# A change to a kernel

A Trainium2 kernel in raw Bass. Each change is traced through the code before it is run; then its result is given, and at the end why.

## The inputs

From the reference program:

~~~python
kernel_name = 'mk_decoder_preln_d1_seqx_r8_9d40ed'
~~~

The reference program's inputs, by name, type and shape:

~~~text
x: float32 [4, 512, 128]
ctx_1024: float32 [4, 77, 128]
L0_attn_w_norm_in: float32 [128]
L0_attn_conv_w: float32 [128, 4]
L0_attn_conv_b: float32 [128]
L0_attn_wq: float32 [128, 512]
L0_attn_wk: float32 [128, 512]
L0_attn_wv: float32 [128, 1024]
L0_attn_w_out: float32 [1024, 128]
L0_attn_w_spike: float32 [128, 512]
L0_attn_w_au: float32 [128, 64]
L0_attn_b_au: float32 [64]
L0_attn_w_ad: float32 [64, 512]
L0_attn_b_ad: float32 [512]
L0_attn_alpha_spike: float32 [1, 8, 64]
L0_attn_w_beta: float32 [128, 8]
L0_attn_b_beta: float32 [8]
L0_attn_beta_spike: float32 [1, 8, 64]
L0_attn_w_hn: float32 [8, 128]
L0_attn_w_u1: float32 [128, 64]
L0_attn_b_u1: float32 [64]
L0_attn_w_u2: float32 [64, 128]
L0_attn_b_u2: float32 [128]
L0_attn_w_ffn: float32 [128]
L0_attn_w_ff1: float32 [128, 512]
L0_attn_w_ff3: float32 [128, 512]
L0_attn_w_ff2: float32 [512, 128]
L0_xattn_Wq: float32 [128, 1024]
L0_xattn_bq: float32 [1024]
L0_xattn_Wk: float32 [128, 1024]
L0_xattn_bk: float32 [1024]
L0_xattn_Wv: float32 [128, 1024]
L0_xattn_bv: float32 [1024]
L0_xattn_Wo: float32 [1024, 128]
L0_xattn_bo: float32 [128]
L0_xattn_ln_gamma: float32 [128]
L0_xattn_ln_beta: float32 [128]
L0_ffn_k0: bool [256, 512]
L0_ffn_k1: bool [512, 512]
L0_ffn_k2: bool [512, 128]
L0_ffn_s0: float32 []
L0_ffn_s1: float32 []
L0_ffn_s2: float32 []
~~~

## The kernel

This version passes the check below. Parts that the changes do not touch are left out, as marked.

~~~python
from contextlib import ExitStack
import concourse.bass as bass
from concourse import mybir
P = 128
F32 = mybir.dt.float32
U32 = mybir.dt.uint32
U8 = mybir.dt.uint8
ACT = mybir.ActivationFunctionType
ALU = mybir.AluOpType
AX = mybir.AxisListType
VEC = {}
_at = 0
# ... lines 13 to 19 left out
def decoder_kernel(nc, x, ctx_in, vec_in, wq, wk, w_spike, wv, w_out, w_au, w_ad, w_beta, w_u1, w_u2,
                   w_ff1, w_ff3, w_ff2, Wq, Wk, Wv, Wo, k0, k1, k2, out):
    B, T, D = x.shape
    TOK = B * T
    NT = TOK // P
    DK, DV = 64, 128
    HP = wq.shape[1] // P
    C = 64
    NC = T // C
    LEVELS = 6
    R = w_au.shape[1]
    FT = w_ff1.shape[1] // P
# ... lines 32 to 34 left out
    CTX = B * S
    assert D == P and 2 * DK == P and DV == P and T == 512 and HP == 4 and XP == 8
    ctx = ExitStack()
    with ctx:
        def sb(name, shape, dt=F32):
            return ctx.enter_context(nc.sbuf_tensor(name, shape, dt))
        def sem(name):
            return ctx.enter_context(nc.semaphore(name))
        bank = [ctx.enter_context(nc.psum_tensor(f"bank{i}", [P, 512], F32)) for i in range(8)]
        qT = sb("qT", [P, HP, TOK])
        kT = sb("kT", [P, HP, TOK])
        gates = sb("gates", [P, 2, HP, TOK])
        aT, bT = gates[:, 0], gates[:, 1]
# ... lines 48 to 54 stand in the diff
        bdones = sb("bdones", [P, P])
# ... lines 56 to 62 stand in the diff
            n = 1
            for s in shape:
                n *= s
            flat = of[:, cursor[0]:cursor[0] + n]
            cursor[0] += n
            assert cursor[0] <= of.shape[1], cursor
            names = "abcd"[:len(shape)]
            if len(shape) == 1:
                return flat
            sizes = {c: s for c, s in zip(names[1:], shape[1:])}
            return flat.rearrange(f"p ({' '.join(names)}) -> p {' '.join(names)}", **sizes)
        def v(name, i=0, rows=P):
            return vec[0:rows, VEC[name][0] + i:VEC[name][0] + i + 1]
# ... lines 76 to 87 left out
        h0T = region([B, T + PAD])
# ... lines 89 to 92 left out
        conv = xn.rearrange("p n d -> p (n d)").rearrange("p (b t) -> p b t", b=B)
        sig = sqn.rearrange("p n d -> p (n d)").rearrange("p (b t) -> p b t", b=B)
        mom = sb("mom", [P, 6, NT])
        half = sb("half", [P, NT])
        w_loaded = sem("w_loaded")
        x_loaded = sem("x_loaded")
        consts = sem("consts")
        setup = sem("setup")
# ... lines 101 to 103 left out
        tr_mm = sem("tr_mm")
        tr_out = sem("tr_out")
# ... lines 106 to 112 stand in the diff
                sp.dma_start(xn, x.rearrange("b t d -> (b t) d").rearrange("(n p) d -> p n d", p=P))\
                    .then_inc(x_loaded, 16)
                sp.dma_start(vec[:, :], vec_in).then_inc(w_loaded, 16)
                for dst, src in ((wsp_sb, w_spike.rearrange("d (a n) -> d a n", a=HP)),
                                 (wq_sb, wq.rearrange("d (a n) -> d a n", a=HP)),
                                 (wk_sb, wk.rearrange("d (a n) -> d a n", a=HP)),
                                 (wau_sb, w_au), (wad_sb, w_ad.rearrange("d (a n) -> d a n", a=HP)),
                                 (wbeta_sb, w_beta),
# ... lines 121 to 127 stand in the diff
                gp.memset(h0T[:, :, 0:PAD], 0.0).then_inc(consts, 1)
                gp.memset(mean_w[:, :], 1.0 / D).then_inc(consts, 1)
                gp.memset(ident[:, :], 0.0).then_inc(consts, 1)
# ... lines 131 to 133 left out
                gp.affine_select(out=ident[:, :], in_=ident[:, :], compare_op=ALU.not_equal, fill=1.0,
                                 base=0, pattern=[[-1, P]], channel_multiplier=1).then_inc(consts, 1)
                def keep_block(t, step, n, width, size, done):
                    gp.affine_select(out=t, in_=t, compare_op=ALU.is_ge, fill=0.0, base=0,
                                     pattern=[[-step, n], [0, width]], channel_multiplier=1).then_inc(consts, 1)
                    gp.wait_ge(consts, done + 1)
                    gp.affine_select(out=t, in_=t, compare_op=ALU.is_ge, fill=0.0, base=size - 1,
                                     pattern=[[step, n], [0, width]], channel_multiplier=-1).then_inc(consts, 1)
                keep_block(bdones[:, :].rearrange("p (a t) -> p a t", a=2), C, 2, C, C, 7)
                done = 9
                for l in range(LEVELS):
                    L = 1 << l
                    late = mask[:, l, :].rearrange("p (j s t) -> p j s t", s=2, t=L)[:, :, 1, :]
                    gp.memset(late, 1.0).then_inc(consts, 1)
                    gp.wait_ge(consts, done + 1)
                    keep_block(late, 2 * L, P // (2 * L), L, L, done + 1)
                    done += 3
                for i, (src, dst) in enumerate(((1, 2), (3, 4))):
                    gp.wait_ge(vn, (4, 8)[i])
                    gp.tensor_tensor(mom[:, dst, :], mom[:, src, :], half[:, :], ALU.pow).then_inc(pn, 1)
            N_CONST = 9 + 3 * LEVELS
            @block.vector
            def _(ve):
                ve.wait_ge(x_loaded, 16)
                ve.tensor_reduce(mom[:, 0, :], xn, AX.X, ALU.add).then_inc(vn, 1)
                ve.wait_ge(vn, 1)
                ve.tensor_scalar(mom[:, 5, :], mom[:, 0, :], 1.0 / D, None, ALU.mult).then_inc(vn, 1)
                ve.wait_ge(vn, 2)
                ve.tensor_tensor(zn, xn, mom[:, 5, :].unsqueeze(2).broadcast_to([P, NT, D]),
                                 ALU.subtract).then_inc(vn, 1)
                ve.wait_ge(an, 1)
                ve.tensor_reduce(mom[:, 0, :], sqn, AX.X, ALU.add).then_inc(setup, 1)
                ve.wait_ge(setup, 1)
                ve.tensor_scalar(mom[:, 1, :], mom[:, 0, :], 1.0 / D, 1e-5, ALU.mult, ALU.add).then_inc(vn, 1)
                ve.wait_ge(pn, 1)
                ve.tensor_tensor(zn, zn, mom[:, 2, :].unsqueeze(2).broadcast_to([P, NT, D]),
# ... lines 170 to 173 left out
                ve.tensor_reduce(mom[:, 0, :], sqn, AX.X, ALU.add).then_inc(vn, 1)
                ve.wait_ge(vn, 7)
                ve.tensor_scalar(mom[:, 3, :], mom[:, 0, :], 1.0 / D, 1e-6, ALU.mult, ALU.add).then_inc(vn, 1)
                ve.wait_ge(pn, 2)
                ve.tensor_tensor(hn, zn, mom[:, 4, :].unsqueeze(2).broadcast_to([P, NT, D]),
                                 ALU.mult).then_inc(vn, 1)
                for n in range(NT // 4):
# ... lines 181 to 187 stand in the diff
                    ve.wait_ge(conv_ok, j)
                    ve.scalar_tensor_tensor(conv, h0T[:, :, j:j + T], v("conv_w", j), conv, ALU.mult, ALU.add)\
                        .then_inc(conv_ok, 1)
                for b in range(B):
                    ve.wait_ge(sig_ok, b + 1)
                    ve.tensor_tensor(hT[:, b * T:(b + 1) * T], conv[:, b], sig[:, b], ALU.mult).then_inc(h_ok, 1)
                ve.tensor_copy(wbeta_rep, wbeta_sb.rearrange("p (a b) -> p a b", b=2).unsqueeze(3)
                               .broadcast_to([P, HP, 2, DK])).then_inc(setup, 1)
# ... lines 196 to 209 stand in the diff
                    ac.activation(h0T[:, b, PAD:], bank[4 + b][:, :], ACT.Copy, scale=v("w_norm")).then_inc(tr_out, 1)
                ac.wait_ge(conv_ok, PAD + 1)
                for b in range(B):
                    ac.activation(sig[:, b], conv[:, b], ACT.Sigmoid).then_inc(sig_ok, 1)
            @block.tensor
            def _(pe):
                pe.wait_ge(consts, N_CONST)
                pe.wait_ge(x_loaded, 16)
                for k, (src, ready) in enumerate(((zn, 5), (hn, 9))):
                    pe.wait_ge(vn, ready)
                    for n in range(NT // 4):
                        for j in range(4):
                            last = pe.transpose(bank[4 * k + n][:, j * P:(j + 1) * P],
                                                src[:, 4 * n + j, :], ident[:, :])
# ... lines 224 to 226 left out
        with nc.Block() as block:
            @block.tensor
            def _(pe):
                with pe.Fori(0, B) as b:
                    for hp in range(HP):
                        pe.wait_ge(sd_ok, b * HP + hp)
                        pe.matmul(bank[hp][:, :], wsp_sb[:, hp, :], hT[:, bass.ds(b * T, T)],
                                  start=True, stop=True).then_inc(sd_mm, 1)
            @block.scalar
            def _(ac):
                with ac.Fori(0, B) as b:
                    for hp in range(HP):
                        ac.wait_ge(sd_mm, b * HP + hp + 1)
                        ac.mul(aT[:, hp, bass.ds(b * T, T)], bank[hp][:, :], 2.0).then_inc(sd_ok, 1)
# ... lines 241 to 251 left out
        STEPS = 64
# ... lines 253 to 261 left out
        with nc.Block() as block:
            @block.vector
            def _(ve):
                ve.memset(neg_mem, 0.0).then_inc(fired, 1)
                with ve.Fori(0, B) as b:
                    with ve.Fori(0, T // B // STEPS) as r:
                        done = (b * (T // B // STEPS) + r) * STEPS
                        for j in range(STEPS):
                            now = mem[:, :, bass.ds(done + j, 1)].squeeze(2)
                            ve.wait_ge(fired, done + j + 1)
                            ve.scalar_tensor_tensor(now, neg_mem, -0.9, now, ALU.mult, ALU.add).then_inc(charged, 1)
                            ve.wait_ge(charged, done + j + 1)
# ... lines 274 to 283 left out
            def _(pe):
                pe.wait_ge(mconst, 6)
                with pe.Fori(0, B) as b:
                    tok = bass.ds(b * T, T)
                    pe.wait_ge(au_ok, b)
                    pe.matmul(bank[7][0:R, :], wau_sb[:, :], hT[:, tok], start=True, stop=True).then_inc(au_mm, 1)
# ... lines 290 to 306 left out
            def _(ac):
                with ac.Fori(0, B) as b:
                    tok = bass.ds(b * T, T)
                    ac.wait_ge(au_mm, b + 1)
                    ac.activation(au_sig, bank[7][0:R, :], ACT.Sigmoid, bias=v("b_au", 0, R)).then_inc(au_sg, 1)
                    for j in range(NQK):
                        ac.wait_ge(qk_mm, b * NQK + j + 1)
                        ac.copy(qk_dst(j, tok), bank[j % 4][:, :]).then_inc(raw_ok, 1)
# ... lines 315 to 319 left out
                    for j in range(NQK):
                        ac.wait_ge(bc_mm, b * NQK + j + 1)
                        ac.wait_ge(qk_ok, b * NQK + j - 1) if j >= 2 else ac.wait_ge(qk_ok, b * NQK)
                        ac.copy(inv_bc[:, j % 2, :], bank[5 + j % 2][:, :]).then_inc(bc_ok, 1)
            @block.gpsimd
            def _(gp):
# ... lines 326 to 331 left out
                for par in range(2):
                    gp.wait_ge(mconst, 3 + par)
# ... lines 334 to 337 left out
                gp.sem_inc(mconst, 1)
                with gp.Fori(0, B) as b:
                    tok = bass.ds(b * T, T)
# ... lines 341 to 359 left out
        with nc.Block() as block:
            @block.tensor
            def _(pe):
                with pe.Fori(0, B) as b:
                    tok = bass.ds(b * T, T)
# ... lines 365 to 377 left out
            def _(ve):
                with ve.Fori(0, B) as b:
                    tok = bass.ds(b * T, T)
                    for g in range(NG):
                        n, s = b * NG + g, g % 2
                        ve.wait_ge(beta_mm, n - 1) if g >= 2 else ve.wait_ge(beta_mm, b * NG)
                        ve.tensor_scalar(spk[:, s, :], aT[:, g, tok], 1.0, None, ALU.is_gt).then_inc(spk_ok, 1)
# ... lines 385 to 391 left out
                        ve.scalar_tensor_tensor(aT[:, g, tok], bank[4 * s + 1][:, :], 0.0, al0[:, s, :],
                                                ALU.is_equal, ALU.max).then_inc(alpha_ok, 1)
                        ve.wait_ge(be0_ok, n + 1)
                        ve.scalar_tensor_tensor(bT[:, g, tok], bank[4 * s + 1][:, :], 0.0, be0[:, s, :],
                                                ALU.is_gt, ALU.mult).then_inc(beta_ok, 1)
            @block.scalar
            def _(ac):
                with ac.Fori(0, B) as b:
# ... lines 400 to 405 left out
                        ac.activation(be0[:, s, :], bank[4 * s + 2][:, :], ACT.Sigmoid, bias=v("b_beta", g))\
                            .then_inc(be0_ok, 1)
# ... lines 408 to 414 stand in the diff
        NE = LEVELS
# ... lines 416 to 432 stand in the diff
        zeroed = sem("zeroed")
        kq_ok = sem("kq_ok")
        ks_ok = sem("ks_ok")
        tot_ok = sem("tot_ok")
        lvl_mm = sem("lvl_mm")
        diag_mm = sem("diag_mm")
        e_ok = sem("e_ok")
        aq_ok = sem("aq_ok")
# ... lines 441 to 444 left out
        z_ok = sem("z_ok")
        dxy_mm = sem("dxy_mm")
        hc_ok = sem("hc_ok")
        kpn_ok = sem("kpn_ok")
        qpb_ok = sem("qpb_ok")
        ksn_mm = sem("ksn_mm")
        ksn_ok = sem("ksn_ok")
# ... lines 452 to 459 left out
        s_mm = sem("s_mm")
        s_ok = sem("s_ok")
        on_ok = sem("on_ok")
        dec_ok = sem("dec_ok")
# ... lines 464 to 473 stand in the diff
            def __init__(self, c, b):
                self.it, self.b, self.slot = c * B + b, b, b % 2
                self.tok = bass.ds(b * T + c * C, C) if not isinstance(c, int) else \
                    slice(b * T + c * C, b * T + c * C + C)
        def rounds(eng, body, finish=None):
# ... lines 479 to 484 stand in the diff
            with eng.Fori(1, NC - 1) as c:
                chunk(c, False, False)
            chunk(NC - 1, False, True)
            if finish:
                finish(Round(NC - 1, B - 1))
        psLv = [t[:, :].rearrange("p (a x t) -> p a x t", a=HP, x=2) for t in psL]
        with nc.Block() as block:
            @block.gpsimd
            def _(gp):
                for t in (state, KS, KPn, QPb):
                    gp.memset(t, 0.0).then_inc(zeroed, 1)
# ... lines 496 to 553 stand in the diff
                                                by.unsqueeze(3).broadcast_to([P, HP, C // (2 * L), L]), ALU.mult)
                    last.then_inc(kq_ok, 1)
                    AQ = AQ2[:, n.slot]
                    mk = mask[:, l, :].rearrange("p (x t) -> p x t", x=2).unsqueeze(1)
                    if l == 0:
                        ve.wait_ge(diag_mm, n.it + 1)
                        ve.tensor_tensor(AQ, psZ[1][:, 0:HP * C].rearrange("p (a t) -> p a t", a=HP)
                                         .unsqueeze(2).broadcast_to([P, HP, 2, C]),
                                         ident[:, :].rearrange("p (x t) -> p x t", x=2).unsqueeze(1)
                                         .broadcast_to([P, HP, 2, C]), ALU.mult).then_inc(aq_ok, 1)
                    ve.wait_ge(aq_ok, n.it * NKQ + l + 1)
                    if l == 0:
                        ve.wait_ge(yt_mm, n.it * G)
                    elif isinstance(n.it, int) and n.it == 0:
                        pass
                    else:
                        ve.wait_ge(z_mm, (n.it - 1) * G * NINV + G * l)
                    ve.tensor_tensor(E[:, l].rearrange("p a (x t) -> p a x t", x=2),
                                     psLv[l % 2][:, :, 0, :].unsqueeze(2).broadcast_to([P, HP, 2, C]),
                                     mk.broadcast_to([P, HP, 2, C]), ALU.mult).then_inc(e_ok, 1)
                    ve.copy_predicated(AQ, mk.broadcast_to([P, HP, 2, C]).bitcast(U32),
                                       psLv[l % 2][:, :, 1, :].unsqueeze(2).broadcast_to([P, HP, 2, C])).then_inc(aq_ok, 1)
                def double(n, l):
                    for g in range(G):
                        ve.wait_ge(dxy_mm, n.it * G * NINV + G * (l - 1) + g + 1)
                        k = 2 if l < NINV else 1
                        ps = psXY[g][:, 0:k * GP * P].rearrange("p (x h t) -> p x h t", x=k, h=GP)
                        ve.tensor_tensor(XY[:, g, 0:k], XY[:, g, 0:k], ps, ALU.subtract).then_inc(xy_ok, 1)
                def normalise(n):
                    ve.wait_ge(rr_ok, n.it + 1)
                    ve.tensor_tensor(On, psO[:, :].rearrange("p (a n) -> p a n", a=HP),
                                     ms[:, 1, :].unsqueeze(2).broadcast_to([P, HP, DV]), ALU.mult).then_inc(on_ok, 1)
                def body(cur, nxt, prev):
# ... lines 587 to 589 left out
                    ve.wait_ge(e_ok, it * LEVELS + 1)
# ... lines 591 to 597 left out
                    if nxt:
                        ve.wait_ge(x_init, it + 1)
                        level(nxt, 0)
                    for g in range(G):
                        ve.wait_ge(yt_mm, it * G + g + 1)
                        ve.tensor_tensor(XY[:, g, 1], ident[:, :].unsqueeze(1).broadcast_to([P, GP, P]),
                                         psXY[g][:, GP * P:].rearrange("p (h t) -> p h t", h=GP),
                                         ALU.subtract).then_inc(xy_ok, 1)
                    for l in range(1, LEVELS):
                        if nxt:
                            level(nxt, l)
                        double(cur, l)
                    ve.wait_ge(dec_ok, it + 1)
                    for hp in range(HP):
                        ve.wait_ge(s_mm, it + 1)
                        ve.scalar_tensor_tensor(state[:, cur.b, hp, :], state[:, cur.b, hp, :],
                                                decay[:, cur.slot, hp:hp + 1], psR[:, hp * DV:(hp + 1) * DV],
                                                ALU.mult, ALU.add).then_inc(s_ok, 1)
                first = Round(0, 0)
                prefixes(first)
                for l in range(LEVELS):
                    level(first, l)
                rounds(ve, body, normalise)
            @block.tensor
            def _(pe):
                pe.wait_ge(zeroed, 6)
                def level(n, l):
# ... lines 625 to 632 stand in the diff
                    if not (isinstance(n.it, int) and n.it <= 2):
                        pe.wait_ge(yout_ok, (n.it - 2) * 2)
                    for hp in range(HP):
                        last = pe.matmul(psZ[1][:, hp * C:(hp + 1) * C], flat(KS, hp), qT[:, hp, n.tok],
                                         start=True, stop=True)
                    last.then_inc(diag_mm, 1)
                def double(n, l):
                    it = n.it
                    for g in range(G):
                        pe.wait_ge(e_ok, it * LEVELS + l + 1)
# ... lines 643 to 651 stand in the diff
                        last.then_inc(z_mm, 1)
                    for g in range(G):
                        pe.wait_ge(z_ok, it * G * NINV + G * (l - 1) + g + 1)
                        for h in range(GP):
                            last = pe.matmul(psXY[g][:, h * P:(h + 1) * P], Z[:, g, h, :],
                                             XY[:, g, 0, h, :], start=True, stop=True)
                            if l < NINV:
                                last = pe.matmul(psXY[g][:, (GP + h) * P:(GP + h + 1) * P], XY[:, g, 0, h, :],
                                                 Z[:, g, h, :], start=True, stop=True)
# ... lines 661 to 669 stand in the diff
                    for hp in range(HP):
                        last = pe.transpose(psZ[1][:, hp * P:(hp + 1) * P], On[:, hp, :], ident[:, :])
# ... lines 672 to 678 stand in the diff
                    pe.wait_ge(e_ok, it * LEVELS + 1)
                    pe.wait_ge(xy_ok, it * G * LEVELS)
                    for g in range(G):
                        for h in range(GP):
                            last = pe.matmul(psXY[g][:, (GP + h) * P:(GP + h + 1) * P], E[:, 0, g * GP + h, :],
                                             ident[:, :], start=True, stop=True)
                        last.then_inc(yt_mm, 1)
# ... lines 686 to 692 stand in the diff
                        if nxt:
                            level(nxt, l + 1)
                    pe.wait_ge(hc_ok, it + 1)
                    pe.wait_ge(s_ok, it * HP)
                    for par in range(2):
                        pe.matmul(psR[C * par:C * par + C, :], hc, wv_sb[:, :, par, :], start=True, stop=False,
                                  skip_group_check=True)
                    pe.wait_ge(kpn_ok, it * 2 + 2)
                    for hp in range(HP):
# ... lines 702 to 707 stand in the diff
                    for hp in range(HP):
                        pe.matmul(psO[:, hp * DV:(hp + 1) * DV], flat(QPb, hp), state[:, cur.b, hp, :],
                                  start=hp == 0, stop=False, skip_group_check=True)
                    pe.wait_ge(res_ok, it + 1)
                    pe.wait_ge(xy_ok, (it + 1) * G * LEVELS)
                    for hp in range(HP):
                        last = pe.matmul(psR[:, hp * DV:(hp + 1) * DV], XY[:, hp // GP, 0, hp % GP, :], res[:, hp, :],
                                         start=True, stop=True)
                    last.then_inc(u_mm, 1)
                    pe.wait_ge(aq_ok, (it + 1) * NKQ)
                    pe.wait_ge(u_ok, it + 1)
                    for hp in range(HP):
                        last = pe.matmul(psO[:, hp * DV:(hp + 1) * DV], flat(AQ2[:, cur.slot], hp), U[:, hp, :],
                                         start=False, stop=True, skip_group_check=True)
# ... lines 722 to 732 stand in the diff
                for l in range(1, LEVELS):
                    level(first, l)
                turn_ks(first)
                rounds(pe, body, turn_out)
            @block.scalar
            def _(ac):
                ac.wait_ge(zeroed, 6)
                def copy_z(n, l):
                    for g in range(G):
                        ac.wait_ge(z_mm, n.it * G * NINV + G * (l - 1) + g + 1)
                        ac.wait_ge(dxy_mm, n.it * G * NINV + G * (l - 2) + g + 1) if l >= 2 else \
                            ac.wait_ge(dxy_mm, n.it * G * NINV)
                        ac.copy(Z[:, g], psZ[g][:, 0:GP * P].rearrange("p (h t) -> p h t", h=GP)).then_inc(z_ok, 1)
                def spread_kq(n):
                    ac.wait_ge(kq_ok, (n.it + 1) * NKQ)
                    ac.wait_ge(o_mm, n.it)
# ... lines 749 to 759 stand in the diff
                        ac.copy(dst[:, :, n.tok], psZ[1][:, :].rearrange("p (a x t) -> p a x t", a=HP, x=2)[:, :, par, :])\
                            .then_inc(yout_ok, 1)
                def body(cur, nxt, prev):
                    it = cur.it
                    ac.copy(hc, hT[:, cur.tok]).then_inc(hc_ok, 1)
                    if prev:
                        keep_out(prev)
                    for l in range(1, NINV):
                        copy_z(cur, l)
                    ac.wait_ge(res_mm, it + 1)
# ... lines 770 to 775 stand in the diff
                    if nxt:
                        spread_kq(nxt)
                    ac.wait_ge(o_mm, it + 1)
                    ac.wait_ge(rr_ok, it)
                    for hp in range(HP):
# ... lines 781 to 788 stand in the diff
        late = gates[:, :, :, :].rearrange("p g a t -> p (g a t)")
# ... lines 790 to 792 left out
        wff1_sb = late_region([FT * P])
        wff3_sb = late_region([FT * P])
        wff2_sb = late_region([FT, D])
# ... lines 796 to 798 left out
        Wo_sb = late_region([XP, D])
# ... lines 800 to 803 left out
        w2_sb = late_region([F2, D])
        k0_sb = late_region([2 * N0 // 4]).bitcast(U8).rearrange("p (a n) -> p a n", a=2)
        k1_sb = late_region([F2 * k1.shape[1] // 4]).bitcast(U8).rearrange("p (a n) -> p a n", a=F2)
        k2_sb = late_region([F2 * D // 4]).bitcast(U8).rearrange("p (a n) -> p a n", a=F2)
# ... lines 808 to 813 stand in the diff
        KB = region([XP, 2, S])
# ... lines 815 to 822 left out
        x_nat = region([T // P, D])
        s0x2 = region([1])
        s1x2 = region([1])
        epsr, epsl = 1e-6, 1e-5
# ... lines 827 to 832 stand in the diff
        row_done = sem("row_done")
# ... lines 834 to 846 left out
        h1_mm, h1_ok, h2_mm, h2_ok = sem("h1_mm"), sem("h1_ok"), sem("h2_mm"), sem("h2_ok")
# ... lines 848 to 859 stand in the diff
                                 (Wo_sb, Wo.rearrange("(a p) d -> p a d", p=P)),
# ... lines 861 to 863 left out
                    sp.dma_start(dst, src).then_inc(tw, 16)
                out_v = out.rearrange("b t d -> (b t) d").rearrange("(b n p) d -> b p n d", p=P, n=NTB)
                x_v = x.rearrange("b t d -> (b t) d").rearrange("(b n p) d -> b p n d", p=P, n=NTB)
                sp.dma_start(x_nat, x_v[0]).then_inc(x_in, 16)
                with sp.Fori(0, B) as b:
                    sp.wait_ge(x1_ok, b + 1)
                    nxt_row = (b + 1) % B
                    sp.dma_start(x_nat, x_v[bass.ds(nxt_row, 1)].squeeze(0)).then_inc(x_in, 16)
                    sp.wait_ge(row_done, b + 1)
                    sp.dma_start(out_v[bass.ds(b, 1)].squeeze(0), m[6].rearrange("p (n d) -> p n d", n=NTB))\
                        .then_inc(stored, 16)
                sp.wait_ge(stored, 16 * B)
            @block.gpsimd
            def _(gp):
                gp.memset(KB, 0.0).then_inc(kb_zero, 1)
                gp.wait_ge(tw, TW_SIGN)
# ... lines 880 to 886 left out
                with gp.Fori(0, B) as b:
                    for n in range(NTB):
                        i = b * NTB + n
                        gp.wait_ge(inv_ok, i + 1)
                        gp.tensor_tensor(PR, PR, smx[:, 2, :].unsqueeze(2).broadcast_to([P, XH, S]), ALU.mult)\
                            .then_inc(pr_ok, 1)
            @block.tensor
            def _(pe):
                pe.wait_ge(ctx_ld, 16)
                for j in range(B):
                    last = pe.transpose(bank[0][:, j * S:(j + 1) * S], ctx_sb[:, j, :], ident[0:S, 0:S])
# ... lines 898 to 902 left out
                def mean(src, centred):
                    pe.matmul(bank[2][:, :], mean_w[:, :], src, start=True, stop=True).then_inc(centred, 1)
                with pe.Fori(0, B) as b:
# ... lines 906 to 911 stand in the diff
                    last.then_inc(at_mm, 1)
# ... lines 913 to 915 left out
                    pe.wait_ge(tw, TW_FF)
                    pe.wait_ge(n_out, b * NORMS + 1)
                    for f in range(FT):
                        if f >= 2:
                            pe.wait_ge(ff_ok, b * FT + f - 1)
                        for j, w in enumerate((wff1_sb, wff3_sb)):
# ... lines 922 to 929 left out
                    for n in range(NTB):
                        last = pe.matmul(bank[0][:, n * P:(n + 1) * P], x_nat[:, n, :], ident[:, :],
# ... lines 932 to 936 left out
                    pe.wait_ge(tw, TW_V)
# ... lines 938 to 963 left out
                    for n in range(NTB):
# ... lines 965 to 980 left out
                        for h in range(XH):
                            a, par = h // 2, h % 2
# ... lines 983 to 1015 left out
            def _(ac):
                ac.wait_ge(ctx_mm, 1)
                ac.copy(ctxT, bank[0][:, 0:B * S].rearrange("p (b s) -> p b s", b=B)).then_inc(ctx_ok, 1)
# ... lines 1019 to 1024 left out
                def square(b, k, src):
                    ac.activation(m[1], src, ACT.Square).then_inc(n_sq, 1)
                with ac.Fori(0, B) as b:
# ... lines 1028 to 1046 left out
                    for j in range(2):
                        for par in range(2):
                            rows = slice(DK * par, DK * par + DK)
# ... lines 1050 to 1054 left out
                    ac.copy(cb, ctxT[:, bass.ds(b, 1), :].squeeze(1)).then_inc(cb_ok, 1)
# ... lines 1056 to 1059 left out
                    for j in range(2):
                        ac.copy(VB[:, j * 512:(j + 1) * 512], bank[2 + j][0:S, :]).then_inc(vb_ok, 1)
# ... lines 1062 to 1090 left out
                    ac.copy(m[6], bank[5][:, :]).then_inc(row_done, 1)
            @block.vector
            def _(ve):
                def invert(b, k):
                    ve.wait_ge(n_rt, b * NORMS + k + 1)
                    ve.reciprocal(m[2], m[2]).then_inc(n_inv, 1)
                    ve.wait_ge(n_inv, b * NORMS + k + 1)
# ... lines 1098 to 1103 stand in the diff
                    ve.scalar_tensor_tensor(m[1][0:R], bank[1][0:R, :], v("b_u1", 0, R), m[0][0:R],
                                            ALU.add, ALU.mult).then_inc(u1_ok, 1)
# ... lines 1106 to 1109 left out
                    ve.tensor_tensor(m[3], m[2], zT[:, tok], ALU.add).then_inc(y1_ok, 1)
# ... lines 1111 to 1162 left out
def pack_vectors(a, np):
    rows = {
# ... lines 1165 to 1203 left out
~~~

## The check

Each version is built for the chip and then run in the instruction-level simulator with its race detector on. The run must end, and the outputs must be finite and agree with the reference within bounds. A version can fail by a data race, a semaphore race, a deadlock, NaN or inf, wrong values, a read of memory that it has not written, or a refusal by the build. The simulator fills memory that was never written with NaN and refuses most reads of bytes that still belong to an earlier tile. The race detector takes semaphore waits and drains, with what follows from them, as order. Queue order serves between TensorE's matmuls and transposes, except in the row-tile case below; on another engine it does not order a compute instruction's write after an earlier compute instruction's read, whatever the distance. It also counts as data races, when nothing orders them, two engines on one PSUM bank and 32-partition quadrant, reads included; two matmuls from different row tiles of one tiling mode into one bank and quadrant; and two Pool instructions in which different Q7 cores both read or both write the same 16 partitions, the cores being counted from each operand's start partition. A wait on an engine's compute instruction covers its earlier compute instructions. Most reads of SBUF or PSUM bytes last written under another tensor's name are refused, padding included.

## Change 1, to the kernel above

~~~diff
--- before.py
+++ after.py
@@ -48,7 +48,6 @@
         zT = sb("zT", [P, TOK])
         hT = sb("hT", [P, TOK])
         wv_sb = sb("wv_sb", [P, HP, 2, DV])
-        wout_sb = sb("wout_sb", [P, 2 * HP, D])
         wu1_sb = sb("wu1_sb", [P, R])
         wu2_sb = sb("wu2_sb", [R, D])
         ident = sb("ident", [P, P])
@@ -56,7 +55,7 @@
         mean_w = sb("mean_w", [P, P])
         mask = sb("mask", [P, LEVELS, P])
         vec = sb("vec", [P, NVEC])
-        WORK = 12500
+        WORK = 12872
         work = sb("work", [P, WORK])
         used = [0]
         def region(shape, of=work, cursor=used):
@@ -106,7 +105,6 @@
         conv_ok = sem("conv_ok")
         sig_ok = sem("sig_ok")
         h_ok = sem("h_ok")
-        N_W = 13
         with nc.Block() as block:
             @block.sync
             def _(sp):
@@ -121,7 +119,6 @@
                                  (wv_sb[:, :, :, :], wv.rearrange("d (a b n) -> d a b n", a=HP, b=2)),
                                  (wu1_sb[:, :], w_u1), (wu2_sb[:, :], w_u2)):
                     sp.dma_start(dst, src).then_inc(w_loaded, 16)
-                sp.dma_start(wout_sb[:, :, :], w_out.rearrange("(h v) d -> v h d", v=DV)).then_inc(w_loaded, 16)
             @block.gpsimd
             def _(gp):
                 gp.memset(half[:, :], -0.5).then_inc(consts, 1)
@@ -181,7 +178,7 @@
                     ve.wait_ge(tr_mm, n + 1)
                     ve.tensor_copy(zT[:, n * 512:(n + 1) * 512], bank[n][:, :])
                 ve.wait_ge(tr_out, NT // 4)
-                ve.wait_ge(w_loaded, 16 * 11)
+                ve.wait_ge(w_loaded, 16 * 10)
                 ve.tensor_scalar(conv, h0T[:, :, 0:T], v("conv_w", 0), v("conv_b"), ALU.mult, ALU.add)\
                     .then_inc(conv_ok, 1)
                 for j in range(1, PAD + 1):
@@ -196,14 +193,11 @@
                 for hp in range(HP):
                     ve.tensor_scalar(bspike_bd[:, hp, :], bdones[:, :], v("beta_spike", hp), None, ALU.mult)\
                         .then_inc(setup, 1)
-                for h in range(2 * HP):
-                    ve.tensor_scalar(wout_sb[:, h, :], wout_sb[:, h, :], v("w_hn", h), None, ALU.mult)\
-                        .then_inc(setup, 1)
             @block.scalar
             def _(ac):
                 ac.wait_ge(vn, 3)
                 ac.activation(sqn, zn, ACT.Square).then_inc(an, 1)
-                ac.wait_ge(w_loaded, 16 * 11)
+                ac.wait_ge(w_loaded, 16 * 10)
                 ac.wait_ge(consts, 2)
                 for b in range(B):
                     ac.wait_ge(tr_mm, NT // 4 + b + 1)
@@ -408,7 +402,7 @@
         used[0] = 0
         state = region([B, HP, DV])
         KS = region([HP, 2, C])
-        KQ = region([2, HP, C])
+        KQ2 = region([2, 2, HP, C])
         KPn = region([HP, 2, C])
         QPb = region([HP, 2, C])
         AQ2 = region([2, HP, 2, C])
@@ -416,17 +410,17 @@
         E = region([NE, HP, P])
         XY = region([2, 2, 2, P])
         Z = region([2, 2, P])
-        KSn = region([HP, P])
+        KSn = region([2, HP, P])
         res = region([HP, DV])
         U = region([HP, DV])
         On = res
         hc = region([C])
         decay = region([2, HP])
-        tot = region([HP * 2 * (2 * C)])
-        ms = region([4, HP])
-        tot_at = [2 * HP * (2 * C - (2 * C >> l)) for l in range(LEVELS)]
-        T2 = [tot[:, tot_at[l]:tot_at[l] + (2 * HP * C >> l)].rearrange("p (a x j) -> p a x j", a=HP, x=2)
-              for l in range(LEVELS)]
+        tot = region([HP * 2 * C])
+        ms = mom[:, 0:4, 0:HP]
+        tot_at = [2 * HP * (C - (2 * C >> l)) for l in range(LEVELS)]
+        tot_of = [None] + [tot[:, tot_at[l]:tot_at[l] + (2 * HP * C >> l)].rearrange("p (a x j) -> p a x j", a=HP, x=2)
+                           for l in range(1, LEVELS)]
         G = 2
         GP = HP // G
         psL, psZ, psXY, psR, psO = bank[0:2], bank[2:4], bank[4:6], bank[6], bank[7]
@@ -464,10 +458,16 @@
         yout_mm = sem("yout_mm")
         yout_ok = sem("yout_ok")
         NKQ = LEVELS + 1
+        NTOT = LEVELS - 1
         NKS = LEVELS + 2
         NINV = LEVELS - 1
         def halves(t):
             return [t[C * par:C * par + C, :, par, :] for par in range(2)]
+        def member(n, l, k):
+            if l == 0:
+                return aT[:, :, n.tok].rearrange("p a (j s) -> p a j s", s=2)[:, :, :, k].unsqueeze(2)\
+                    .broadcast_to([P, HP, 2, C // 2])
+            return tot_of[l].rearrange("p a x (j s) -> p a x j s", s=2)[:, :, :, :, k]
         def flat(t, hp):
             return t[:, hp].rearrange("p x t -> p (x t)")
         class Round:
@@ -479,6 +479,8 @@
             def chunk(c, first, last):
                 for b in range(B):
                     nxt = Round(c, b + 1) if b + 1 < B else None if last else Round(c + 1, 0)
+                    if nxt:
+                        nxt.after = Round(c, b + 2) if b + 2 < B else None if last else Round(c + 1, b + 2 - B)
                     prev = Round(c, b - 1) if b else None if first else Round(c - 1, B - 1)
                     body(Round(c, b), nxt, prev)
             chunk(0, True, False)
@@ -496,58 +498,70 @@
                 gp.memset(ms[:, 2, :], -0.5).then_inc(zeroed, 1)
                 gp.memset(ms[:, 3, :], 1e-6).then_inc(zeroed, 1)
                 gp.wait_ge(zeroed, 6)
-                def build(n):
-                    gp.tensor_copy(T2[0], aT[:, :, n.tok].unsqueeze(2).broadcast_to([P, HP, 2, C])).then_inc(tot_ok, 1)
+                def products(n):
+                    for l in range(NTOT):
+                        if l:
+                            gp.wait_ge(tot_ok, n.it * NTOT + l)
+                        gp.tensor_tensor(tot_of[l + 1], member(n, l, 0), member(n, l, 1), ALU.mult).then_inc(tot_ok, 1)
+                def total(n):
+                    gp.wait_ge(tot_ok, (n.it + 1) * NTOT)
+                    gp.tensor_tensor(decay[:, n.slot, :], tot_of[NTOT][:, :, 0, 0], tot_of[NTOT][:, :, 0, 1],
+                                     ALU.mult).then_inc(dec_ok, 1)
+                def suffixes(n):
                     if not (isinstance(n.it, int) and n.it == 0):
                         gp.wait_ge(ksn_mm, n.it)
-                    gp.wait_ge(tot_ok, n.it * LEVELS + 1)
                     for par, dst in enumerate(halves(KS)):
                         rows = slice(C * par, C * par + C)
                         gp.tensor_tensor(dst, kT[rows, :, n.tok], bT[rows, :, n.tok], ALU.mult).then_inc(ks_ok, 1)
                         gp.wait_ge(ks_ok, n.it * NKS + par + 1)
                     for l in range(LEVELS):
                         L = 1 << l
-                        pair = T2[l].rearrange("p a x j -> p (a x j)").rearrange("p (j s) -> p j s", s=2)
-                        if l < LEVELS - 1:
-                            gp.tensor_tensor(T2[l + 1].rearrange("p a x j -> p (a x j)"), pair[:, :, 0],
-                                             pair[:, :, 1], ALU.mult).then_inc(tot_ok, 1)
-                        else:
-                            gp.tensor_tensor(decay[:, n.slot, :], T2[l][:, :, 0, 0], T2[l][:, :, 0, 1],
-                                             ALU.mult).then_inc(dec_ok, 1)
                         gp.wait_ge(lvl_mm, n.it * LEVELS + l + 1)
                         if l == 0:
                             gp.wait_ge(diag_mm, n.it + 1)
-                        first = KS.rearrange("p a x (j s t) -> p (a x j) s t", s=2, t=L)[:, :, 0, :]
-                        gp.tensor_tensor(first, first, pair[:, :, 1].unsqueeze(2).broadcast_to([P, HP * C // L, L]),
-                                         ALU.mult).then_inc(ks_ok, 1)
-                        if l < LEVELS - 1:
-                            gp.wait_ge(tot_ok, n.it * LEVELS + l + 2)
+                        if l == 0:
+                            first = KS[:, :, :, 0:C:2]
+                            by = member(n, 0, 1)
+                        else:
+                            first = KS.rearrange("p a x (j s t) -> p (a x j) s t", s=2, t=L)[:, :, 0, :]
+                            by = tot_of[l].rearrange("p a x (j s) -> p (a x j) s", s=2)[:, :, 1]\
+                                .unsqueeze(2).broadcast_to([P, HP * C // L, L])
+                        gp.tensor_tensor(first, first, by, ALU.mult).then_inc(ks_ok, 1)
                         gp.wait_ge(ks_ok, n.it * NKS + l + 3)
                 def body(cur, nxt, prev):
                     if nxt:
                         gp.wait_ge(s_ok, cur.it * HP)
-                        gp.wait_ge(kq_ok, cur.it * NKQ + NKQ)
-                        build(nxt)
+                        total(nxt)
+                        suffixes(nxt)
+                        if nxt.after:
+                            gp.wait_ge(kq_ok, (cur.it + 2) * NKQ)
+                            products(nxt.after)
                     gp.wait_ge(o_sq, cur.it + 1)
                     gp.tensor_tensor(ms[:, 0, :], ms[:, 0, :], ms[:, 3, :], ALU.add).then_inc(ms_ok, 1)
                     gp.wait_ge(ms_ok, cur.it + 1)
                     gp.tensor_tensor(ms[:, 1, :], ms[:, 0, :], ms[:, 2, :], ALU.pow).then_inc(rr_ok, 1)
-                build(Round(0, 0))
+                products(Round(0, 0))
+                total(Round(0, 0))
+                suffixes(Round(0, 0))
+                gp.wait_ge(kq_ok, NKQ)
+                products(Round(0, 1))
                 rounds(gp, body)
             @block.vector
             def _(ve):
                 ve.wait_ge(zeroed, 6)
                 def prefixes(n):
-                    ve.wait_ge(kpn_ok, n.it * 2)
-                    ve.wait_ge(lvl_mm, n.it * LEVELS)
+                    if not (isinstance(n.it, int) and n.it <= 1):
+                        ve.wait_ge(kpn_ok, (n.it - 1) * 2)
+                    KQ = KQ2[:, n.slot]
                     ve.tensor_tensor(KQ[:, 0], kT[:, :, n.tok], aT[:, :, n.tok], ALU.mult)
                     ve.tensor_tensor(KQ[:, 1], qT[:, :, n.tok], aT[:, :, n.tok], ALU.mult).then_inc(kq_ok, 1)
                 def level(n, l):
                     L = 1 << l
-                    second = KQ.rearrange("p x a (j s t) -> p x a j s t", s=2, t=L)[:, :, :, :, 1, :]
-                    by = T2[l][:, :, 0, :].rearrange("p a (j s) -> p a j s", s=2)[:, :, :, 0]
+                    second = KQ2[:, n.slot].rearrange("p x a (j s t) -> p x a j s t", s=2, t=L)[:, :, :, :, 1, :]
+                    by = member(n, l, 0)[:, :, 0]
                     ve.wait_ge(lvl_mm, n.it * LEVELS + l + 1)
-                    ve.wait_ge(tot_ok, n.it * LEVELS + l + 1)
+                    if l:
+                        ve.wait_ge(tot_ok, n.it * NTOT + l)
                     ve.wait_ge(kq_ok, n.it * NKQ + l + 1)
                     for x_ in range(2):
                         last = ve.tensor_tensor(second[:, x_], second[:, x_],
@@ -625,8 +639,10 @@
                     pe.wait_ge(kq_ok, n.it * NKQ + l + 1)
                     pe.wait_ge(ks_ok, n.it * NKS + l + 2)
                     pe.wait_ge(aq_ok, n.it * NKQ + l) if l >= 2 else pe.wait_ge(aq_ok, n.it * NKQ)
+                    if l == 0:
+                        pe.wait_ge(ksn_ok, n.it)
                     for hp in range(HP):
-                        last = pe.matmul(psL[l % 2][:, hp * P:(hp + 1) * P], flat(KS, hp), KQ[:, :, hp, :],
+                        last = pe.matmul(psL[l % 2][:, hp * P:(hp + 1) * P], flat(KS, hp), KQ2[:, n.slot, :, hp, :],
                                          start=True, stop=True)
                     last.then_inc(lvl_mm, 1)
                 def diagonal(n):
@@ -643,9 +659,8 @@
                         pe.wait_ge(x_init, it + 1)
                         pe.wait_ge(xy_ok, it * G * LEVELS + G * (l - 1) + g + 1)
                         if l == 1:
-                            pe.wait_ge(ksn_ok, it + 1)
                             pe.wait_ge(yout_ok, it * 2)
-                            pe.wait_ge(aq_ok, n.after)
+                            pe.wait_ge(aq_ok, n.diag_out)
                         for h in range(GP):
                             last = pe.matmul(psZ[g][:, h * P:(h + 1) * P], E[:, l, g * GP + h, :],
                                              XY[:, g, 1, h, :], start=True, stop=True)
@@ -661,9 +676,9 @@
                         last.then_inc(dxy_mm, 1)
                 def turn_ks(n):
                     pe.wait_ge(ks_ok, (n.it + 1) * NKS)
-                    pe.wait_ge(z_ok, n.it * G * NINV)
+                    pe.wait_ge(aq_ok, n.it * NKQ + LEVELS)
                     for hp in range(HP):
-                        last = pe.transpose(psZ[0][:, hp * P:(hp + 1) * P], flat(KS, hp), ident[:, :])
+                        last = pe.transpose(psL[0][:, hp * P:(hp + 1) * P], flat(KS, hp), ident[:, :])
                     last.then_inc(ksn_mm, 1)
                 def turn_out(n):
                     pe.wait_ge(on_ok, n.it + 1)
@@ -672,7 +687,7 @@
                     last.then_inc(yout_mm, 1)
                 def body(cur, nxt, prev):
                     it = cur.it
-                    cur.after = (it + 1) * NKQ + (1 if nxt else 0)
+                    cur.diag_out = (it + 1) * NKQ + (1 if nxt else 0)
                     if nxt:
                         level(nxt, 0)
                         diagonal(nxt)
@@ -686,7 +701,7 @@
                     if nxt:
                         level(nxt, 1)
                     if prev:
-                        pe.wait_ge(aq_ok, cur.after)
+                        pe.wait_ge(aq_ok, cur.diag_out)
                         turn_out(prev)
                     for l in range(1, NINV):
                         double(cur, l)
@@ -702,6 +717,8 @@
                         last = pe.matmul(psR[:, hp * DV:(hp + 1) * DV], flat(KPn, hp), state[:, cur.b, hp, :],
                                          start=False, stop=True, skip_group_check=True)
                     last.then_inc(res_mm, 1)
+                    if nxt:
+                        turn_ks(nxt)
                     double(cur, NINV)
                     pe.wait_ge(qpb_ok, it * 2 + 2)
                     pe.wait_ge(on_ok, it)
@@ -722,11 +739,9 @@
                     last.then_inc(o_mm, 1)
                     pe.wait_ge(ksn_ok, it + 1)
                     for hp in range(HP):
-                        last = pe.matmul(psR[:, hp * DV:(hp + 1) * DV], KSn[:, hp, :], U[:, hp, :],
+                        last = pe.matmul(psR[:, hp * DV:(hp + 1) * DV], KSn[:, cur.slot, hp, :], U[:, hp, :],
                                          start=True, stop=True)
                     last.then_inc(s_mm, 1)
-                    if nxt:
-                        turn_ks(nxt)
                 first = Round(0, 0)
                 level(first, 0)
                 diagonal(first)
@@ -749,11 +764,10 @@
                     for x_, dst, done, by in ((1, QPb, qpb_ok, 1.0), (0, KPn, kpn_ok, -1.0)):
                         for par in range(2):
                             rows = slice(C * par, C * par + C)
-                            ac.mul(dst[rows, :, par, :], KQ[rows, x_], by).then_inc(done, 1)
+                            ac.mul(dst[rows, :, par, :], KQ2[rows, n.slot, x_], by).then_inc(done, 1)
                 def keep_ks(n):
                     ac.wait_ge(ksn_mm, n.it + 1)
-                    ac.wait_ge(s_mm, n.it)
-                    ac.copy(KSn, psZ[0][:, :].rearrange("p (a n) -> p a n", a=HP)).then_inc(ksn_ok, 1)
+                    ac.copy(KSn[:, n.slot], psL[0][:, :].rearrange("p (a n) -> p a n", a=HP)).then_inc(ksn_ok, 1)
                 def keep_out(n):
                     ac.wait_ge(yout_mm, n.it + 1)
                     for par, dst in enumerate((qT, kT)):
@@ -770,6 +784,9 @@
                     ac.wait_ge(yout_mm, it)
                     ac.copy(res, psR[:, :].rearrange("p (a n) -> p a n", a=HP)).then_inc(res_ok, 1)
                     copy_z(cur, NINV)
+                    if nxt:
+                        ac.wait_ge(s_mm, it)
+                        keep_ks(nxt)
                     ac.wait_ge(u_mm, it + 1)
                     ac.wait_ge(s_mm, it)
                     ac.copy(U, psR[:, :].rearrange("p (a n) -> p a n", a=HP)).then_inc(u_ok, 1)
@@ -781,8 +798,6 @@
                         last = ac.activation(res[:, hp, :], psO[:, hp * DV:(hp + 1) * DV], ACT.Square,
                                              scale=DV ** -0.5, accum_out=ms[:, 0, hp:hp + 1])
                     last.then_inc(o_sq, 1)
-                    if nxt:
-                        keep_ks(nxt)
                 spread_kq(Round(0, 0))
                 keep_ks(Round(0, 0))
                 rounds(ac, body, keep_out)
@@ -808,6 +823,7 @@
         NTB = T // P
         Q2 = late_region([XP, T])
         XO = Q2
+        wout_sb = region([2 * HP, D])
         ctx_sb = region([B, D])[0:S]
         ctxT = region([B, S])
         cb = region([S])
@@ -827,6 +843,7 @@
         NP3 = [(0, 3), (3, 3), (6, 2)]
         tw = sem("tail_w")
         ctx_ld = sem("ctx_ld")
+        wout_ok = sem("wout_ok")
         signs = sem("signs")
         ctx_mm, ctx_ok = sem("ctx_mm"), sem("ctx_ok")
         kb_zero = sem("kb_zero")
@@ -848,12 +865,13 @@
         h3_mm, y_ok, yt2_mm = sem("h3_mm"), sem("y_ok"), sem("yt2_mm")
         NORMS = 4
         CEN = 3
-        TW_FF, TW_Q, TW_K, TW_V, TW_O, TW_SIGN = 16 * 3, 16 * 4, 16 * 5, 16 * 6, 16 * 7, 16 * 10
+        TW_OUT, TW_FF, TW_Q, TW_K, TW_V, TW_O, TW_SIGN = (16 * n for n in (1, 4, 5, 6, 7, 8, 11))
         with nc.Block() as block:
             @block.sync
             def _(sp):
                 sp.dma_start(ctx_sb, ctx_in.rearrange("b s d -> s b d")).then_inc(ctx_ld, 16)
-                for dst, src in ((wff1_sb, w_ff1), (wff3_sb, w_ff3),
+                for dst, src in ((wout_sb, w_out.rearrange("(h v) d -> v h d", v=DV)),
+                                 (wff1_sb, w_ff1), (wff3_sb, w_ff3),
                                  (wff2_sb, w_ff2.rearrange("(a p) d -> p a d", p=P)),
                                  (Wq_sb, Wq.rearrange("d (a n) -> d a n", a=XP)),
                                  (Wk_sb, Wk.rearrange("d (a n) -> d a n", a=XP)), (Wv_sb, Wv),
@@ -906,6 +924,7 @@
                     tok = bass.ds(b * T, T)
                     pe.wait_ge(row_done, b)
                     pe.matmul(bank[1][0:R, :], wu1_sb[:, :], zT[:, tok], start=True, stop=True).then_inc(u1_mm, 1)
+                    pe.wait_ge(wout_ok, 2 * HP)
                     for h in range(2 * HP):
                         last = pe.matmul(bank[0][:, :], wout_sb[:, h, :], (qT, kT)[h % 2][:, h // 2, tok],
                                          start=h == 0, stop=h == 2 * HP - 1)
@@ -1098,6 +1117,10 @@
                 def centre(b, k, src):
                     ve.wait_ge(mean_mm, b * CEN + k + 1)
                     ve.tensor_tensor(m[0], src, bank[2][:, :], ALU.subtract).then_inc(n_cen, 1)
+                ve.wait_ge(tw, TW_OUT)
+                for h in range(2 * HP):
+                    ve.tensor_scalar(wout_sb[:, h, :], wout_sb[:, h, :], v("w_hn", h), None, ALU.mult)\
+                        .then_inc(wout_ok, 1)
                 with ve.Fori(0, B) as b:
                     tok = bass.ds(b * T, T)
                     ve.wait_ge(u1_sig, b + 1)
~~~

### Trace

1. Hunks in order.
 - `wout_sb` stops being its own tensor, `WORK` goes 12500→12872, and `N_W` and the `w_out` load leave the setup block.
 - `w_loaded` waits drop to `16 * 10`, and the in-place `w_hn` scaling leaves the setup block.
 - `KQ`→`KQ2` and `KSn` get two slots, `tot` halves, and `ms` moves into `mom`.
 - `member` reads level 0 straight from `aT`, `nxt.after` is added, and Pool `build` splits into `products`/`total`/`suffixes`.
 - Vector `prefixes`/`level` change waits. PE `level`, `double` and `turn_ks` change (psZ[0]→psL[0], turned earlier).
 - ACT `keep_ks` moves up.
 - Tail: `wout_sb` region, `wout_ok`, `TW_*` shifted.

2. Setup loads. Before: `vec`, nine loop entries (wsp, wq, wk, wau, wad, wbeta, wv, wu1, wu2) and `w_out`, 11 in all. After: 10, and both waits ask for 160, so they ask for every load. `N_W = 13` matched neither count, so it does not look like the source of a wait. The `setup` increments removed came last in the vector block.

3. Space in the main phase. B is 4, as `x` is [4, 512, 128]. In words:
 - state 2048, KS 512, KQ2 1024, KPn 512, QPb 512, AQ2 1024: 5632.
 - E 3072, XY 1024, Z 512, KSn 1024: 11264.
 - res 512, U 512, hc 64, decay 8, tot 512: 12872.
 This equals `WORK`, so the assert holds. SBUF overall shrinks by 1024−372 words. The tail gains 1024 words in the same region; its full total needs left-out lines.

4. `tot_at`: l=1 gives 0 with 256 words, l=2 gives 256 with 128, l=5 gives 8·(64−4)=480 with 16, ending at 496 of 512. Views are disjoint. `member(n,0,k)` is [P,4,2,32] with x at step 0, matching `tot_of[1]`. `KS[:, :, :, 0:C:2]` is also [P,4,2,32], the old s=0 elements. Values agree with the old pairs.

5. Does `tot_ok` count right? `products` gives 5 per round. Product l writes `tot_of[l+1]` as increment it·5+l+1. Vector level l waits `n.it * NTOT + l`, the increment of `tot_of[l]`. `total` waits (it+1)·5, covering `tot_of[5]`. Round 0 gives 1..5, round 1 gives 6..10; matching.

6. Can `products(nxt.after)` overwrite `tot` still being read? Vector readers are level 1..5 of `nxt`; Pool waits `kq_ok, (cur.it + 2) * NKQ`, the last product of round cur.it+1. Pool's own reads are in `products`, `total` and `suffixes`; the last `gp.wait_ge(ks_ok, n.it * NKS + l + 3)` with l=5 asks for the 8th increment, and a wait covers earlier Pool instructions. The prologue waits `NKQ` before `products(Round(0,1))`. In the last chunk b=2 gives `after` None and b=3 gives `nxt` None. Closed.

7. `decay` slot: `total(nxt)` overwrites what round cur.it−1 read; `gp.wait_ge(s_ok, cur.it * HP)` stands before it. Pool cores: the par=1 half starts at partition 64, so cores shift, but `ks_ok` waits stand after each half, and the first wait covers `total` as well.

8. `prefixes` lost the `lvl_mm` wait. Who still reads `KQ2[slot]` of round n−2? PE level 5 of n−2: the vector engine itself waited `lvl_mm, n.it*LEVELS+6` in level 5 of that round. ACT `spread_kq(n−2)`: `kpn_ok, (n.it - 1) * 2` covers rounds through n−2, and its QPb copies come earlier on ACT. Rounds 0 and 1 use fresh slots. No gap is left.

9. `turn_ks` now writes psL[0]. Levels 0, 2, 4 use that bank. `aq_ok` has one increment for the diagonal and then level l is number l+2, so level 4 is 6 = `LEVELS`, exactly the wait `n.it * NKQ + LEVELS`. Level 5 reads psL[1]. ACT then reads psL[0] after `ksn_mm`. The next PE write is `level(.,0)` of the following round, which waits `ksn_ok, n.it`: for round 1 that is 1, keep_ks(0) finished. The PSUM rule in the Trainium skill forbids two engines on one bank and quadrant; these waits keep them apart.

10. psZ[0] lost its `ksn_ok` wait in `double`. Its only remaining users are the z products and `copy_z`; before level-1 writing of a new round PE has already passed `z_ok` of the old round's level 5 in `double(cur, NINV)`. Closed by that wait.

11. `KSn` slot: keep_ks(nxt) overwrites what round cur.it−1 used; ACT waits `s_mm, it` first, which counts rounds 0..it−1. The reader waits `ksn_ok, it + 1`, and the first is supplied by the prologue.

12. Is there a cycle around the earlier turn? PE in body(cur) reaches `turn_ks(nxt)` after levels 0..5 of nxt. It needs `ks_ok` 8 of nxt: Pool needs `lvl_mm` 6 (issued), `diag_mm`, `ksn_mm` of cur (previous body) and `tot_ok` of nxt (previous body). It needs `aq_ok` of level 4: vector runs that before `double(cur,4)` and needs `z_mm` G·4 of cur, already issued by PE. Level 5 of vector waits for `z_mm` of double 5, which PE issues after the turn, but the turn does not need level 5. Pool's `kq_ok` wait needs only the multiplication part of level 5, which stands before that `z_mm` wait. ACT `keep_ks` follows `copy_z(cur, NINV)` and its `ksn_mm` is earlier in PE order. No cycle.

13. `ms = mom[:, 0:4, 0:HP]`: `mom` is a separate tensor, last used in an earlier block. The constants at rows 2 and 3 are written again under the same name and counted in `zeroed` 6. Row 0 comes from `accum_out`, row 1 from Pool, before their readers.

14. Tail `wout_sb`: the DMA is first in the `tw` loop, in a new block, into bytes of `work`, the same name. Vector waits `tw, TW_OUT` = 16. The DMA page of the Trainium skill warns that several in-flight DMAs on one semaphore can fill a count early. Does that matter here? All loads sit on the SP queue, and `TW_FF` asked for 48 of 160 in the version that passes, so the checker accepted partial counts in this loop; whether lines 861 to 863 hold anything that orders them is not printed. The risk remains on this access, though small. Other constants shift by one: FF 4, Q 5, K 6, V 7, O 8, SIGN 11, matching the order. PE waits `wout_ok, 2 * HP` = 8 before `wout_sb` is read, and vector gives exactly 8 ahead of its loop.

15. Remaining: `cur.after`→`diag_out` is renamed at its three printed uses, and nothing clashes with the new `nxt.after`. `KQ2` replaces the tensor `KQ`, and `tot_of`, with `aT` at level 0, replaces `T2`.

16. Weighing: no ordering hole or wrong count was found. The riskiest new access is the turn into psL[0], closed by `pe.wait_ge(aq_ok, n.it * NKQ + LEVELS)` and `pe.wait_ge(ksn_ok, n.it)`. What remains open is the unprinted tail region total and the partial `tw` wait. The forecast is a pass.

Verdict before the run: it passes the check (chance of passing: 84 in 100).

### Result

The version failed with a semaphore race.

~~~text
SemaphoreRace: DVE (I-8468) waits for semaphore $172 tail_w >= 16, which can be met by SP (I-7694) (incremented it to 16) and also by SP (I-7703) (incremented it to 160): on hardware the wait may pass after either.
~~~

## Trying a fix

Step 14 met this wait and let it pass: DVE's `ve.wait_ge(tw, TW_OUT)` asks for 16, while SP's later loads, I-7703 among them with its increment to 160, raise `tail_w` unordered against I-7694. The `w_out` load needs a count that no other load in flight can fill.

~~~diff
--- before.py
+++ after.py
@@ -866,11 +866,11 @@
         NORMS = 4
         CEN = 3
-        TW_OUT, TW_FF, TW_Q, TW_K, TW_V, TW_O, TW_SIGN = (16 * n for n in (1, 4, 5, 6, 7, 8, 11))
+        TW_FF, TW_Q, TW_K, TW_V, TW_O, TW_SIGN = (16 * n for n in (3, 4, 5, 6, 7, 10))
         with nc.Block() as block:
             @block.sync
             def _(sp):
                 sp.dma_start(ctx_sb, ctx_in.rearrange("b s d -> s b d")).then_inc(ctx_ld, 16)
-                for dst, src in ((wout_sb, w_out.rearrange("(h v) d -> v h d", v=DV)),
-                                 (wff1_sb, w_ff1), (wff3_sb, w_ff3),
+                sp.dma_start(wout_sb, w_out.rearrange("(h v) d -> v h d", v=DV)).then_inc(w_loaded, 16)
+                for dst, src in ((wff1_sb, w_ff1), (wff3_sb, w_ff3),
                                  (wff2_sb, w_ff2.rearrange("(a p) d -> p a d", p=P)),
                                  (Wq_sb, Wq.rearrange("d (a n) -> d a n", a=XP)),
@@ -1118,5 +1118,5 @@
                     ve.wait_ge(mean_mm, b * CEN + k + 1)
                     ve.tensor_tensor(m[0], src, bank[2][:, :], ALU.subtract).then_inc(n_cen, 1)
-                ve.wait_ge(tw, TW_OUT)
+                ve.wait_ge(w_loaded, 16 * 11)
                 for h in range(2 * HP):
                     ve.tensor_scalar(wout_sb[:, h, :], wout_sb[:, h, :], v("w_hn", h), None, ALU.mult)\
~~~

`w_loaded` stands at 160 after setup, whose waits on Vector and Scalar count all ten loads. The tail load alone brings it to 176, so the wait for `16 * 11` has one possible source. The `tw` loop and its counts return to those of the passing kernel, and no semaphore is added. The risk is that the early wait hid a fault in the tail, or that an unprinted line uses `w_loaded`. A pass is the likelier outcome. Chance of passing: 85 in 100.

The patched version passed the check.

The pass confirms that a count of its own for the `w_out` load removes the race; the patched version was not run on a chip. It cures the fault: `w_loaded` has reached 160 before this block, so 176 needs this load. Nothing of the change is given up, and the later load and the tail region stay. Waits such as `pe.wait_ge(tw, TW_FF)` remain partial counts; both passing versions hold them.

## Why change 1 failed

The check text lists a semaphore race as a fault. Unless the engine's earlier waits already show the count reached, a wait for at least a count on these loads, 16 each, tolerates a further increment only when that increment is ordered after the wait, or after the increments that the wait counted. Being issued later on the same queue orders no load's completion here.

Before the change, the `w_out` load was the eleventh on `w_loaded`, and both setup waits asked for `16 * 11`, the full total. No increment was left over to fill the count early.

A chip can be harmed too. The Trainium skill's DMA page says a DMA's engines finish independently and that DMAs in flight on one semaphore can fill a count early. DVE could then scale bytes not yet landed, and the late data would stay unscaled (not run).

The trace in hindsight. Step 14 went wrong. It raised the right question, cited the DMA warning about several DMAs on one semaphore, and then called the risk small because `TW_FF` "asked for 48 of 160 in the version that passes, so the checker accepted partial counts". That took a different wait as evidence. `pe.wait_ge(tw, TW_FF)` sits on PE inside the loop over `b`, after other work of that block. `ve.wait_ge(tw, TW_OUT)` stands on DVE before its loop, and no wait printed ahead of it in that block shows that a load has finished. Its acceptance had to be judged by itself.

The printed code was enough to refuse it: a wait for one load's worth on a shared semaphore, and no completion wait printed between the loads. Step 16 then named the psL[0] turn as the riskiest access and left this wait as a remainder. The recounts of space and of `tot_ok`, `aq_ok` and `ksn_ok`, in steps 3, 5 and 9, stand; the patched version keeps those lines and passes.

To carry over. When a load joins a series of DMAs on a shared semaphore and a new wait asks for only part of the total, check what makes that count mean that load alone. An older partial wait on the same semaphore is no evidence, because it may sit behind other waits.
